# A change to a kernel

A Trainium2 kernel in Tile for eight cores. Each change is traced through the code before it is run; then its result is given, and at the end why.

## The inputs

From the reference program:

~~~python
kernel_name = 'mk_flamingo_gated_d1_seqx_r4_3ae2ac'
~~~

The reference program's inputs, by name, type and shape, before any split over the cores:

~~~text
x: bfloat16 [8, 512, 256]
ctx_1024: bfloat16 [8, 512, 256]
g_xattn: bfloat16 [1]
g_ffn: bfloat16 [1]
L0_xattn_Wq: bfloat16 [256, 256]
L0_xattn_bq: bfloat16 [256]
L0_xattn_Wk: bfloat16 [256, 256]
L0_xattn_bk: bfloat16 [256]
L0_xattn_Wv: bfloat16 [256, 256]
L0_xattn_bv: bfloat16 [256]
L0_xattn_Wo: bfloat16 [256, 256]
L0_xattn_bo: bfloat16 [256]
L0_ffn_clip_x: bfloat16 [1]
L0_ffn_clip_down: bfloat16 [1]
L0_ffn_w_gate: bfloat16 [704, 256]
L0_ffn_w_up: bfloat16 [704, 256]
L0_ffn_w_down: bfloat16 [256, 704]
~~~

## The kernel

This version passes the check below.

~~~python
import contextlib
import ml_dtypes
import numpy as np
import concourse.bass as bass
import concourse.tile as tile
from concourse import mybir
from concourse.libnrt import CoreAddress, get_dma_mask_from_physical, logical_to_physical_core_id
F32 = mybir.dt.float32
BF16 = mybir.dt.bfloat16
F16 = mybir.dt.float16
ALU = mybir.AluOpType
ACT = mybir.ActivationFunctionType
AX = mybir.AxisListType
ENG = mybir.EngineType
MAGIC = 12582912.0
C16 = 1536.0
ALL = ("core_a", "core_b", "hbm")
GRP = [list(range(8))]
def input_shard_spec():
    return {"x": (None, ALL, None), "ctx_1024": (None, ALL, None)}
def kernel(tc, ins, outs):
    nc = tc.nc
    out = outs[0]
    x, ctx = ins["x"], ins["ctx_1024"]
    V, S, G, T = nc.vector, nc.scalar, nc.gpsimd, nc.tensor
    cm = np.zeros((128, 132), np.float32)
    p = np.arange(128)
    cm[:, :128] = np.eye(128)
    cm[:, 128] = (p % 32) < 16
    cm[:, 129] = (p % 32) >= 16
    cm[:, 130] = -cm[:, 129]
    cdram = nc.inline_tensor(cm)
    bdram = nc.inline_tensor(np.eye(128).astype(ml_dtypes.bfloat16))
    es = contextlib.ExitStack()
    with es:
        cp = es.enter_context(tc.sbuf_pool(name="const", bufs=1))
        wp = es.enter_context(tc.sbuf_pool(name="work", bufs=1))
        ps = es.enter_context(tc.psum_pool(name="ps", bufs=1))
        cx = cp.tile([128, 4, 256], BF16, name="cx")
        xt = cp.tile([128, 4, 256], BF16, name="xt")
        identb = cp.tile([128, 128], BF16, name="identb")
        cst = cp.tile([128, 132], F32, name="cst")
        w_sb = {n: cp.tile([128, 2, 256], BF16, name="w" + n) for n in ("Wq", "Wk", "Wv", "Wo")}
        def ld_w(eng, n):
            eng.dma_start(out=w_sb[n][:], in_=ins["L0_xattn_" + n][:, :].rearrange("(c p) n -> p c n", p=128))
        nc.sync.dma_start(out=cx[:], in_=ctx[:, :, :].flatten().rearrange("(t p d) -> p t d", p=128, d=256))
        nc.scalar.dma_start(out=identb[:], in_=bdram[:])
        ld_w(nc.sync, "Wk")
        nc.sync.dma_start(out=xt[:], in_=x[:, :, :].flatten().rearrange("(t p d) -> p t d", p=128, d=256))
        nc.sync.dma_start(out=cst[:], in_=cdram[:])
        ld_w(nc.sync, "Wq")
        ld_w(nc.sync, "Wv")
        wgu = cp.tile([128, 2, 6, 256], BF16, name="wgu")
        wd = cp.tile([128, 2, 704], BF16, name="wd")
        for i, n in enumerate(("L0_ffn_w_gate", "L0_ffn_w_up")):
            nc.sync.dma_start(out=wgu[:, i, 0:5, :], in_=ins[n][0:640, :].rearrange("(c p) d -> p c d", p=128))
            nc.sync.dma_start(out=wgu[0:64, i, 5, :], in_=ins[n][640:704, :])
        nc.sync.dma_start(out=wd[:], in_=ins["L0_ffn_w_down"][:, :].rearrange("(c p) i -> p c i", p=128))
        ld_w(nc.sync, "Wo")
        bq3 = cp.tile([1, 3, 256], BF16, name="bq3")
        nc.scalar.dma_start(out=bq3[:, 1, :], in_=ins["L0_xattn_bk"][:].unsqueeze(0))
        nc.scalar.dma_start(out=bq3[:, 0, :], in_=ins["L0_xattn_bq"][:].unsqueeze(0))
        bo = cp.tile([128, 256], BF16, name="bo")
        sc4 = cp.tile([128, 4], BF16, name="sc4")
        identf = cst[:, :128]
        identh = cp.tile([128, 128], F16, name="identh")
        one1 = cp.tile([1, 64], BF16, name="one1")
        ones16 = cp.tile([128, 1], F16, name="ones16")
        negc = cp.tile([128, 1], F32, name="negc")
        mhalf = cp.tile([128, 4], F32, name="mhalf")
        c16 = cp.tile([128, 1], F32, name="c16")
        dummy = cp.tile([128, 1], F32, name="dummy")
        Qbd = wp.tile([128, 4, 8, 4, 64], F16, name="Qbd")
        wkd = cp.tile([128, 2, 16, 2, 16], BF16, name="wkd")
        wqd = cp.tile([128, 2, 16, 2, 16], BF16, name="wqd")
        bqkd = cp.tile([1, 2, 16, 2, 16], BF16, name="bqkd")
        bqkf = cp.tile([128, 2, 4], F32, name="bqkf")
        front = wp.tile([128, 8192], F16, name="front", tag="E3")
        mKA = front[:, 0:1024].rearrange("p (i k q b) -> p i k q b", i=16, k=2, q=4)
        mKB = front[:, 1024:2048].rearrange("p (i k q b) -> p i k q b", i=16, k=2, q=4)
        xnT = front[:, 2048:4096].rearrange("p (a c t) -> p a c t", a=2, c=2)
        mV = front[0:64, 4096:6144].rearrange("p (b d) -> p b d", b=8)
        KA = wp.tile([128, 8, 16, 2, 4, 8], F16, name="KA")
        KB = wp.tile([128, 8, 16, 2, 4, 8], F16, name="KB")
        Vs = wp.tile([128, 4, 8, 256], F16, name="Vs")
        def dup_w(dst, n, eng):
            for d in range(2):
                eng.tensor_copy(out=dst[:, :, :, d, :], in_=w_sb[n][:].rearrange("p c (h d) -> p c h d", d=16))
        def ln_stats(src, nm):
            st = wp.tile([128, 4, 6], F32, name="st" + nm)
            mv = wp.tile([128, 4, 2], F32, name="mv" + nm)
            ve = wp.tile([128, 4], F32, name="ve" + nm)
            rs = wp.tile([128, 4], F32, name="rs" + nm)
            def one(t):
                V.bn_stats(out=st[:, t, :], in_=src[:, t, :])
                V.bn_aggr(out=mv[:, t, :], in_=st[:, t, :])
                V.tensor_scalar(out=ve[:, t:t + 1], in0=mv[:, t, 1:2], scalar1=1e-5, scalar2=None, op0=ALU.add)
                G.tensor_tensor(out=rs[:, t:t + 1], in0=ve[:, t:t + 1], in1=mhalf[:, t:t + 1], op=ALU.pow)
            return mv, rs, one
        with tc.manual_schedule(engines={ENG.PE, ENG.Activation, ENG.DVE, ENG.Pool}):
            wz = cp.tile([128, 512], BF16, name="wz")
            def warm(n):
                pw = ps.tile([128, 512], F32, name="pw", tag="m", bufs=4)
                for _ in range(n):
                    T.matmul(pw[:], lhsT=wz[:, 0:128], rhs=wz[:], start=True, stop=True)
            V.memset(wz[:], 0.0)
            G.memset(negc[:], -3.0)
            G.memset(one1[:], 1.0)
            G.memset(ones16[:], 1.0)
            S.activation(out=dummy[:], in_=negc[:], func=ACT.Exp)
            V.memset(Qbd[:, 0:3], 0.0)
            nc.gpsimd.dma_start(out=bq3[:, 2, :], in_=ins["L0_xattn_bv"][:].unsqueeze(0))
            for i, n in enumerate(("g_xattn", "g_ffn", "L0_ffn_clip_x", "L0_ffn_clip_down")):
                nc.gpsimd.dma_start(out=sc4[:, i:i + 1], in_=ins[n][:].partition_broadcast(128))
            nc.gpsimd.dma_start(out=bo[:], in_=ins["L0_xattn_bo"][:].partition_broadcast(128))
            G.memset(mhalf[:], -0.5)
            G.memset(Qbd[:, 3], 0.0)
            G.memset(c16[:], C16)
            warm(7)
            cT = wp.tile([128, 2, 512], BF16, name="cT")
            ptc = []
            for dc in range(2):
                pt = ps.tile([128, 512], BF16, name="ptc", tag="m", bufs=4)
                for t in range(4):
                    T.transpose(pt[:, t * 128:(t + 1) * 128], cx[:, t, dc * 128:(dc + 1) * 128], identb[:])
                ptc.append(pt)
            dup_w(wkd, "Wk", V)
            S.copy(out=cT[:, 0], in_=ptc[0][:])
            V.tensor_copy(out=cT[:, 1], in_=ptc[1][:])
            for d in range(2):
                V.tensor_copy(out=bqkd[:, :, :, d, :], in_=bq3[:, 0:2].rearrange("p c (h d) -> p c h d", d=16))
            pb0 = ps.tile([128, 2, 4], F32, name="pb0", tag="sc", bufs=2)
            for i in range(2):
                for qd in range(4):
                    T.matmul(pb0[:, i, qd:qd + 1], lhsT=bqkd[:, i, qd * 4:qd * 4 + 4].rearrange("p a b c -> p (a b c)"), rhs=one1[:, 0:1], start=True, stop=True)
            V.tensor_copy(out=bqkf[:], in_=pb0[:])
            st1 = wp.tile([128, 4, 6], F32, name="st1")
            mv = wp.tile([128, 4, 2], F32, name="mv1")
            ve1 = wp.tile([128, 4], F32, name="ve1")
            rs = wp.tile([128, 4], F32, name="rs1")
            for t in range(4):
                V.bn_stats(out=st1[:, t, :], in_=xt[:, t, :])
            for t in range(4):
                V.bn_aggr(out=mv[:, t, :], in_=st1[:, t, :])
            V.tensor_scalar(out=ve1[:], in0=mv[:, :, 1], scalar1=1e-5, scalar2=None, op0=ALU.add)
            for t in range(4):
                G.tensor_tensor(out=rs[:, t:t + 1], in0=ve1[:, t:t + 1], in1=mhalf[:, t:t + 1], op=ALU.pow)
            bqs = cp.tile([128, 4], F32, name="bqs")
            for qd in range(4):
                pk = ps.tile([128, 8, 2, 2, 16], F32, name="pk", tag="m", bufs=4)
                for dc in range(2):
                    T.matmul(pk[:], lhsT=wkd[:, dc, qd * 4:qd * 4 + 4].rearrange("p a b c -> p (a b c)"), rhs=cT[:, dc, :], start=dc == 0, stop=dc == 1)
                for kp, m_ in enumerate((mKA, mKB)):
                    S.activation(out=m_[:, :, :, qd, :].rearrange("p i k b -> p b k i"), in_=pk[:, :, kp], func=ACT.Identity, bias=bqkf[:, 1, qd:qd + 1])
            V.tensor_scalar(out=bqs[:], in0=bqkf[:, 0, :], scalar1=0.25, scalar2=None, op0=ALU.mult)
            ccm = tc.collective(replica_groups=GRP, shared_outs=[KA[:], KB[:], Vs[:]], sems=3)
            cc = ccm.__enter__()
            flat = "p r i k q b -> p r (i k q b)"
            for K_, m_, sem in ((KA, mKA, cc.sems[0]), (KB, mKB, cc.sems[1])):
                inc = cc.remote_dma_broadcast_einops(K_[:].rearrange(flat), m_.rearrange("p i k q b -> p (i k q b)"), remote_sem=sem, repeat="R p f -> S p R f")
                cc.wait_inc(sem, inc, acquire=[K_[:]])
            xn = wp.tile([128, 4, 256], F32, name="xn")
            for t in range(4):
                V.tensor_scalar(out=xn[:, t, :], in0=xt[:, t, :], scalar1=mv[:, t, 0:1], scalar2=rs[:, t:t + 1],
                                op0=ALU.subtract, op1=ALU.mult)
            dup_w(wqd, "Wq", G)
            warm(3)
            pts = [ps.tile([128, 512], F32, name="pt", tag="m", bufs=4) for dc in range(2)]
            for t in range(4):
                for dc in range(2):
                    T.transpose(pts[dc][:, t * 128:(t + 1) * 128], xn[:, t, dc * 128:(dc + 1) * 128], identf)
            for dc in range(2):
                S.copy(out=xnT[:, 0, dc, :], in_=pts[dc][:])
                V.tensor_tensor(out=xnT[:, 1, dc, :], in0=pts[dc][:], in1=xnT[:, 0, dc, :], op=ALU.subtract)
            warm(2)
            V.tensor_copy(out=identh[:], in_=identf)
            th = cp.tile([128, 4], F32, name="th")
            S.activation(out=th[:, 0:2], in_=sc4[:, 0:2], func=ACT.Tanh)
            S.activation(out=th[:, 2:4], in_=sc4[:, 2:4], func=ACT.Tanh, scale=0.5)
            pqs = []
            for qd in range(4):
                pq = ps.tile([128, 512], F32, name="pq", tag="m", bufs=4)
                n = 0
                for hl in range(2):
                    for dc in range(2):
                        T.matmul(pq[:], lhsT=wqd[:, dc, qd * 4:qd * 4 + 4].rearrange("p a b c -> p (a b c)"), rhs=xnT[:, hl, dc, :], start=n == 0, stop=n == 3)
                        n += 1
                pqs.append(pq)
            def q1(qd):
                qh = front[:, 6144 + 512 * (qd % 2):6656 + 512 * (qd % 2)]
                tq_ = wp.tile([128, 512], F32, name="qt", tag="qf", bufs=2)
                S.activation(out=qh, in_=pqs[qd][:], func=ACT.Identity, scale=0.25, bias=bqs[:, qd:qd + 1])
                G.tensor_scalar(out=tq_[:], in0=qh, scalar1=cst[:, 130:131], scalar2=bqs[:, qd:qd + 1], op0=ALU.mult, op1=ALU.add)
                return tq_
            def q2(qd, tq_):
                qs = front[:, 7168 + 512 * (qd % 2):7680 + 512 * (qd % 2)]
                V.scalar_tensor_tensor(out=qs, in0=pqs[qd][:], scalar=0.25, in1=tq_[:], op0=ALU.mult, op1=ALU.add)
                for hh in range(4):
                    o = Qbd[32 * hh:32 * hh + 32, qd, :, hh, :]
                    i_ = qs[32 * hh:32 * hh + 32, :].rearrange("p (b q) -> p b q", b=8)
                    if hh == 3:
                        S.copy(out=o, in_=i_)
                    else:
                        (G if hh == 2 else V).tensor_copy(out=o, in_=i_)
            t0_ = q1(0)
            t1_ = q1(1)
            q2(0, t0_)
            t0_ = q1(2)
            q2(1, t1_)
            t1_ = q1(3)
            q2(2, t0_)
            q2(3, t1_)
            def vproj(b):
                pv = ps.tile([64, 256], F32, name="pv", tag="m", bufs=4)
                for dc in range(2):
                    T.matmul(pv[:], lhsT=cT[:, dc, b * 64:b * 64 + 64], rhs=w_sb["Wv"][:, dc, :], start=dc == 0, stop=False)
                T.matmul(pv[:], lhsT=one1[:], rhs=bq3[:, 2, :], start=False, stop=True)
                V.tensor_copy(out=mV[:, b, :], in_=pv[:])
            def vsend():
                inc = 0
                for kc in range(4):
                    inc += cc.remote_dma_broadcast_einops(Vs[:, kc].rearrange("p b d -> p (b d)"), mV[kc * 16:kc * 16 + 16].rearrange("p b d -> p (b d)"),
                                                          remote_sem=cc.sems[2], repeat="R p f -> S (R p) f")
                cc.wait_inc(cc.sems[2], inc, acquire=[Vs[:]])
                ccm.__exit__(None, None, None)
            sg = cp.tile([128, 2], F32, name="sg")
            V.tensor_scalar(out=sg[:], in0=th[:, 2:4], scalar1=1.0, scalar2=0.5 / 127.0, op0=ALU.add, op1=ALU.mult)
            def kview(kc, qd, b):
                return (KA, KB)[kc // 2][:, :, :, kc % 2, qd, b].rearrange("p r i -> p (r i)")
            E = [wp.tile([128, 8, 1024], F16, name=f"E{kc}") for kc in range(4)]
            rr = wp.tile([128, 4, 64], F32, name="rr")
            rb = wp.tile([128, 4, 1, 64], F16, name="rb")
            am = wp.tile([128, 14], F32, name="am")
            ainv = wp.tile([128, 14], F32, name="ainv")
            wo_par = cp.tile([128, 2, 2, 256], BF16, name="wo_par")
            xb = wp.tile([128, 4, 256], F32, name="xb")
            pS = {}
            def scores(s):
                kc, b = divmod(s, 8)
                pe = ps.tile([128, 1024], F32, name="pe", tag="sc", bufs=2)
                for qd in range(4):
                    if s == 0:
                        warm(4 if qd < 2 else 3)
                    T.matmul(pe[:, qd * 256:(qd + 1) * 256], lhsT=kview(kc, qd, b),
                             rhs=Qbd[:, qd, b].rearrange("p a q -> p (a q)"), start=True, stop=True)
                S.activation(out=E[kc][:, b], in_=pe[:], func=ACT.Exp, bias=negc[:])
            def pre(eng, kc, b):
                pp = wp.tile([128, 1024], F16, name="pp", bufs=2)
                eng.tensor_tensor(out=pp[:], in0=E[kc][:, b], in1=E[kc][:, b + 1], op=ALU.add)
                return pp[:]
            def sums(kc, src, first=False, last=False):
                if first:
                    pS[kc] = ps.tile([128, 64], F32, name="pS", tag="m", bufs=4)
                for g in range(16):
                    T.matmul(pS[kc][:], lhsT=identh[:], rhs=src[:, g * 64:(g + 1) * 64], start=first and g == 0, stop=last and g == 15)
            def recips(kc):
                V.reciprocal(out=rr[:, kc], in_=pS[kc][:])
                V.tensor_scalar(out=rb[:, kc, 0, :], in0=rr[:, kc], scalar1=512.0, scalar2=None, op0=ALU.mult)
            def mult(eng, kc, b):
                ev = E[kc][:, b].rearrange("p (g q) -> p g q", q=64)
                eng.tensor_tensor(out=ev, in0=ev, in1=rb[:, kc].to_broadcast([128, 16, 64]), op=ALU.mult)
            okh = wp.tile([128, 4, 64], F16, name="okh")
            bad = wp.tile([1, 1], mybir.dt.int32, name="bad")
            def guard(k0, k1):
                V.tensor_scalar(out=okh[:, k0:k1], in0=rr[:, k0:k1], scalar1=1.0 / 6.0e4, scalar2=None, op0=ALU.is_ge)
                V.scalar_tensor_tensor(out=okh[:, k0:k1], in0=rr[:, k0:k1], scalar=50.0, in1=okh[:, k0:k1], op0=ALU.is_le, op1=ALU.mult)
            def wquant(i, c):
                if i < 2:
                    tq = wp.tile([128, 256], F16, name="tq", bufs=2)
                    src, sc = wgu[:, i, c, :], ainv[:, i * 6 + c:i * 6 + c + 1]
                else:
                    tq = wp.tile([128, 704], F16, name="tq2")
                    src, sc = wd[:, c, :], ainv[:, 12 + c:13 + c]
                G.tensor_scalar(out=tq[:], in0=src, scalar1=sc, scalar2=C16, op0=ALU.mult, op1=ALU.add)
                G.tensor_scalar(out=src, in0=tq[:], scalar1=1.0, scalar2=-C16, op0=ALU.mult, op1=ALU.add)
            def xbias(t):
                if t == 0:
                    G.tensor_scalar(out=xb[:, 3, :], in0=bo[:], scalar1=th[:, 0:1], scalar2=None, op0=ALU.mult)
                G.tensor_tensor(out=xb[:, t, :], in0=xb[:, 3, :], in1=xt[:, t, :], op=ALU.add)
            wjobs = [("x", 0), ("x", 1), ("x", 2), ("x", 3)] + [(i, c) for i in range(2) for c in range(6)] + [(2, 0), (2, 1)]
            pend = {}
            for s in range(32):
                kc, b = divmod(s, 8)
                scores(s)
                if s in (0, 1, 2, 3, 4, 7, 11, 12):
                    vproj((0, 1, 2, 3, 4, 7, 11, 12).index(s))
                if kc < 3:
                    if b == 5:
                        sums(kc, pend[kc, 0], first=True)
                    elif b == 6:
                        sums(kc, pend[kc, 2])
                else:
                    if b == 4:
                        sums(3, E[3][:, 0], first=True)
                    elif b == 5:
                        sums(3, E[3][:, 1])
                    elif b == 6:
                        sums(3, pend[3, 2])
                    elif b == 7:
                        sums(3, E[3][:, 4])
                        sums(3, E[3][:, 5])
                if kc and b == 0:
                    sums(kc - 1, pend[kc - 1, 4])
                elif kc and b == 1:
                    sums(kc - 1, E[kc - 1][:, 6])
                elif kc and b == 2:
                    sums(kc - 1, E[kc - 1][:, 7], last=True)
                if b == 4:
                    pend[kc, 2] = pre(V, kc, 2)
                if b == 6 and kc < 3:
                    pend[kc, 4] = pre(V, kc, 4)
                if kc and b == 3:
                    recips(kc - 1)
                if kc == 3 and b >= 3:
                    for m in ((0, 1), (2, 3), (4,), (5, 6), (7,))[b - 3]:
                        mult(V, 2, m)
                elif s >= 11 and s < 27:
                    k_, m = divmod(s - 11, 8)
                    mult(V, k_, m)
                if s in (5, 7):
                    i = s // 7
                    V.tensor_reduce(out=am[:, i * 6:i * 6 + 6], in_=wgu[:, i], axis=AX.X, op=ALU.max, apply_absolute_value=True)
                elif s == 8:
                    V.tensor_reduce(out=am[:, 12:14], in_=wd[:], axis=AX.X, op=ALU.max, apply_absolute_value=True)
                    V.tensor_scalar(out=am[:], in0=am[:], scalar1=1e-30, scalar2=1.0 / 127.0, op0=ALU.max, op1=ALU.mult)
                    V.reciprocal(out=ainv[:], in_=am[:])
                elif s == 9:
                    for par in range(2):
                        V.tensor_scalar(out=wo_par[:, par], in0=w_sb["Wo"][:], scalar1=cst[:, 128 + par:129 + par], scalar2=None, op0=ALU.mult)
                if s == 1:
                    G.memset(wgu[64:128, :, 5, :], 0.0)
                if s == 13:
                    vsend()
                if b == 2 and kc < 3:
                    pend[kc, 0] = pre(G, kc, 0)
                elif wjobs and (s >= 9 or s >= 4 and wjobs[0][0] == "x"):
                    j = wjobs.pop(0)
                    xbias(j[1]) if j[0] == "x" else wquant(*j)
            assert not wjobs, wjobs
            wguT = wp.tile([128, 2, 2, 768], BF16, name="wguT")
            wdT = wp.tile([128, 6, 256], BF16, name="wdT")
            def wguT_make(i):
                pt = ps.tile([128, 2, 1024], BF16, name="ptw", tag="sc", bufs=2)
                for dc in range(2):
                    for c in range(6):
                        T.transpose(pt[:, dc, c * 128:(c + 1) * 128], wgu[:, i, c, dc * 128:(dc + 1) * 128], identb[:])
                S.copy(out=wguT[:, i], in_=pt[:, :, 0:768])
            def wdT_make(ic):
                n = 128 if ic < 5 else 64
                pt = ps.tile([128, 256], BF16, name="ptd", tag="m", bufs=4)
                for c in range(2):
                    T.transpose(pt[:n, c * 128:(c + 1) * 128], wd[:, c, ic * 128:ic * 128 + n], identb[:])
                S.copy(out=wdT[:n, ic, :], in_=pt[:n, :])
            sums(3, E[3][:, 6])
            sums(3, E[3][:, 7], last=True)
            recips(3)
            po2 = [ps.tile([128, 2, 2, 2, 64], F32, name="po", tag="m", bufs=4) for _ in range(4)]
            def av(kc, b):
                po = po2[b // 2]
                for half in range(2):
                    for j in range(4):
                        hp = half * 4 + j
                        T.matmul(po[32 * j:32 * j + 32, half, :, b % 2, :], lhsT=Vs[:, kc, b, 32 * hp:32 * hp + 32],
                                 rhs=E[kc][:, b, hp * 128:hp * 128 + 128],
                                 start=kc == 0 and b % 2 == 0 and half == 0,
                                 stop=kc == 3 and b % 2 == 1 and half == 1, tile_position=(0, 32 * j))
            for kc in range(3):
                for b in range(8):
                    av(kc, b)
            for b in range(3):
                mult(V, 3, b)
            guard(0, 4)
            pf = ps.tile([1, 256], F32, name="pf", tag="sc", bufs=2)
            T.matmul(pf[:], lhsT=ones16[:], rhs=okh[:].rearrange("p a q -> p (a q)"), start=True, stop=True)
            mult(V, 3, 3)
            mult(V, 3, 4)
            okc = wp.tile([1, 1], F32, name="okc")
            V.tensor_reduce(out=okc[:], in_=pf[:], axis=AX.X, op=ALU.min)
            V.tensor_scalar(out=bad[:], in0=okc[:], scalar1=1000.0, scalar2=None, op0=ALU.is_lt)
            mult(V, 3, 5)
            mult(V, 3, 6)
            mult(G, 3, 7)
            OT = wp.tile([128, 2, 4, 2, 2, 128], F16, name="OT")
            x1 = wp.tile([128, 4, 256], F32, name="x1")
            xn2 = wp.tile([128, 4, 256], F32, name="xn2", tag="xn")
            mx4 = wp.tile([128, 4], F32, name="mx4")
            nmr = wp.tile([128, 4], F32, name="nmr")
            mv2, rs2, one2 = ln_stats(x1, "2")
            py = {}
            px2 = {}
            def o_evac(bp):
                pin = po2[bp][:].rearrange("p h r b q -> p (h r b q)")
                oh = OT[:, 0, bp].rearrange("p h r q -> p (h r q)")
                ol = OT[:, 1, bp].rearrange("p h r q -> p (h r q)")
                S.activation(out=oh, in_=pin, func=ACT.Copy, scale=1.0 / 512)
                V.scalar_tensor_tensor(out=ol, in0=pin, scalar=1.0 / 512, in1=oh, op0=ALU.mult, op1=ALU.subtract)
            def wo(bp):
                pt = ps.tile([128, 256], F32, name="py", tag="sc" if bp < 2 else "m", bufs=2 if bp < 2 else 4)
                py[bp] = pt[:]
                n = 0
                for hl in range(2):
                    for half in range(2):
                        for par in range(2):
                            T.matmul(py[bp], lhsT=OT[:, hl, bp, half, par, :], rhs=wo_par[:, par, half, :],
                                     start=n == 0, stop=n == 7)
                            n += 1
            def ln2a(t):
                V.scalar_tensor_tensor(out=x1[:, t, :], in0=py[t], scalar=th[:, 0:1], in1=xb[:, t, :], op0=ALU.mult, op1=ALU.add)
                one2(t)
            def ln2b(t):
                V.scalar_tensor_tensor(out=nmr[:, t:t + 1], in0=mv2[:, t, 0:1], scalar=-1.0, in1=rs2[:, t:t + 1], op0=ALU.mult, op1=ALU.mult)
                S.activation(out=xn2[:, t, :], in_=x1[:, t, :], func=ACT.Identity, scale=rs2[:, t:t + 1], bias=nmr[:, t:t + 1])
                V.tensor_reduce(out=mx4[:, t:t + 1], in_=xn2[:, t, :], axis=AX.X, op=ALU.max, apply_absolute_value=True)
                for dc in range(2):
                    if t == 0:
                        px2[dc] = ps.tile([128, 512], F32, name="px2", tag="m", bufs=4)
                    T.transpose(px2[dc][:, t * 128:(t + 1) * 128], xn2[:, t, dc * 128:(dc + 1) * 128], identf)
            for b in range(8):
                av(3, b)
            def exact_softmax():
                mx2 = wp.tile([128, 2, 64], F32, name="mx2", tag="cT")
                mxp, mxa = mx2[:, 0], mx2[:, 1]
                sd = xn2
                for kc in range(4):
                    for rnd in range(2):
                        for b in range(8):
                            pe = ps.tile([128, 1024], F32, name="pe", tag="sc", bufs=2)
                            for qd in range(4):
                                T.matmul(pe[:, qd * 256:(qd + 1) * 256], lhsT=kview(kc, qd, b),
                                         rhs=Qbd[:, qd, b].rearrange("p a q -> p (a q)"), start=True, stop=True)
                            if rnd == 0:
                                V.tensor_reduce(out=mxp if b else mxa, in_=pe[:].rearrange("p (g q) -> p q g", q=64), axis=AX.X, op=ALU.max)
                                if b:
                                    V.tensor_tensor(out=mxa, in0=mxa, in1=mxp, op=ALU.max)
                            else:
                                V.tensor_tensor(out=sd[:].rearrange("p t (g q) -> p (t g) q", q=64), in0=pe[:].rearrange("p (g q) -> p g q", q=64),
                                                in1=mxa.unsqueeze(1).to_broadcast([128, 16, 64]), op=ALU.subtract)
                                S.activation(out=E[kc][:, b], in_=sd[:].rearrange("p t d -> p (t d)"), func=ACT.Exp)
                    V.tensor_reduce(out=mxp, in_=E[kc][:].rearrange("p b (g q) -> p q b g", q=64), axis=AX.XY, op=ALU.add)
                    V.reciprocal(out=rr[:, kc], in_=mxp)
                    V.tensor_scalar(out=rb[:, kc, 0, :], in0=rr[:, kc], scalar1=512.0, scalar2=None, op0=ALU.mult)
                    for b in range(8):
                        mult(V, kc, b)
                for kc in range(4):
                    for b in range(8):
                        av(kc, b)
            flag = nc.values_load(bad[:], engines=(ENG.PE, ENG.Activation, ENG.DVE), min_val=0, max_val=1)
            with tc.If(flag > 0):
                exact_softmax()
            o_evac(0)
            o_evac(1)
            o_evac(2)
            wo(0)
            wo(1)
            wo(2)
            ln2a(0)
            o_evac(3)
            wo(3)
            ln2a(1)
            ln2b(0)
            ln2a(2)
            ln2b(1)
            wguT_make(0)
            ln2a(3)
            ln2b(2)
            ln2b(3)
            wguT_make(1)
            S.activation(out=dummy[:], in_=negc[:], func=ACT.Silu)
            warm(2)
            def allmax(part, n, nm):
                g8 = wp.tile([128, 8, n], F32, name="g8" + nm)
                with tc.collective(replica_groups=GRP, shared_outs=[g8[:]], sems=1) as cc:
                    (recv,) = cc.sems
                    inc = cc.remote_dma_broadcast_einops(g8[:], part, remote_sem=recv, repeat="R p f -> S p R f")
                    cc.wait_inc(recv, inc, acquire=[g8[:]])
                m1 = wp.tile([128, 1], F32, name="m1" + nm)
                V.tensor_reduce(out=m1[:], in_=g8[:].rearrange("p r f -> p (r f)"), axis=AX.X, op=ALU.max)
                pm = ps.tile([128, 128], F32, name="pm" + nm, tag="m", bufs=4)
                T.matmul(pm[:], lhsT=m1[:].to_broadcast([128, 128]), rhs=identf, start=True, stop=True)
                m2 = wp.tile([128, 1], F32, name="m2" + nm)
                V.tensor_reduce(out=m2[:], in_=pm[:], axis=AX.X, op=ALU.max)
                return m2
            gx = allmax(mx4[:], 4, "x")
            eva = wp.tile([128, 4, 8, 256], BF16, name="eva", tag="KA")
            ev = [eva[:, t] for t in range(4)]
            G.memset(eva[:].rearrange("p t r d -> p (t r d)").bitcast(F32), 0.0)
            sx = wp.tile([128, 1], F32, name="sx")
            V.tensor_scalar(out=sx[:], in0=gx[:], scalar1=1e-30, scalar2=sg[:, 0:1], op0=ALU.max, op1=ALU.mult)
            isx = wp.tile([128, 1], F32, name="isx")
            V.reciprocal(out=isx[:], in_=sx[:])
            xq = [wp.tile([128, 512], F16, name=f"xq{dc}") for dc in range(2)]
            warm(4)
            def clip(v):
                V.tensor_scalar(out=v, in0=v, scalar1=C16 + 127, scalar2=C16 - 128, op0=ALU.min, op1=ALU.max)
            def unmagic(v, eng):
                eng.tensor_scalar(out=v, in0=v, scalar1=C16, scalar2=None, op0=ALU.subtract)
            S.activation(out=xq[1][:], in_=px2[1][:], func=ACT.Identity, scale=isx[:], bias=c16[:])
            V.tensor_scalar(out=xq[0][:], in0=px2[0][:], scalar1=isx[:], scalar2=C16, op0=ALU.mult, op1=ALU.add)
            for dc in range(2):
                clip(xq[dc][:])
                unmagic(xq[dc][:], V)
            sgu = wp.tile([128, 12], F32, name="sgu")
            V.tensor_scalar(out=sgu[:], in0=am[:, 0:12], scalar1=sx[:], scalar2=None, op0=ALU.mult)
            h = wp.tile([128, 6, 512], F32, name="h", tag="E1")
            hm = wp.tile([128, 6], F32, name="hm")
            G.memset(hm[:], 0.0)
            G.memset(h[64:128, 5, :], 0.0)
            swdB = wp.tile([128, 256], F32, name="swdB")
            for ic in range(6):
                n = 128 if ic < 5 else 64
                if ic % 2 == 0:
                    pgt = ps.tile([128, 2, 512], F32, name="pg", tag="sc", bufs=2)
                    pg = [pgt[:, 0, :], pgt[:, 1, :]]
                else:
                    pg = [ps.tile([128, 512], F32, name="pgm", tag="m", bufs=4)[:] for _ in range(2)]
                for i in range(2):
                    for dc in range(2):
                        T.matmul(pg[i][:n, :], lhsT=wguT[:, i, dc, ic * 128:ic * 128 + n], rhs=xq[dc][:], start=dc == 0, stop=dc == 1)
                sl = wp.tile([128, 512], F32, name="sl", tag="qf", bufs=2)
                S.activation(out=sl[:n], in_=pg[0][:n, :], func=ACT.Silu, scale=sgu[:n, ic:ic + 1])
                if ic in (1, 3):
                    us = wp.tile([128, 512], F32, name="us", tag="pp", bufs=2)
                    S.activation(out=us[:n], in_=pg[1][:n, :], func=ACT.Copy, scale=sgu[:n, 6 + ic:7 + ic])
                    G.tensor_tensor(out=h[:n, ic, :], in0=us[:n], in1=sl[:n], op=ALU.mult)
                else:
                    V.scalar_tensor_tensor(out=h[:n, ic, :], in0=pg[1][:n, :], scalar=sgu[:n, 6 + ic:7 + ic], in1=sl[:n],
                                           op0=ALU.mult, op1=ALU.mult)
                for k in {0: (0,), 2: (2, 1), 4: (4, 3), 5: (5,)}.get(ic, ()):
                    m = 128 if k < 5 else 64
                    V.tensor_reduce(out=hm[:m, k:k + 1], in_=h[:m, k, :], axis=AX.X, op=ALU.max, apply_absolute_value=True)
            pb = ps.tile([128, 256], F32, name="pb", tag="m", bufs=4)
            for c in range(2):
                T.matmul(pb[:, c * 128:(c + 1) * 128], lhsT=am[:, 12 + c:13 + c].to_broadcast([128, 128]), rhs=identf, start=True, stop=True)
            for ic in range(6):
                wdT_make(ic)
            gh = allmax(hm[:], 6, "h")
            warm(5)
            sh = wp.tile([128, 1], F32, name="sh")
            V.tensor_scalar(out=sh[:], in0=gh[:], scalar1=1e-30, scalar2=sg[:, 1:2], op0=ALU.max, op1=ALU.mult)
            ish = wp.tile([128, 1], F32, name="ish")
            V.reciprocal(out=ish[:], in_=sh[:])
            V.tensor_scalar(out=swdB[:], in0=pb[:], scalar1=th[:, 1:2], scalar2=sh[:], op0=ALU.mult, op1=ALU.mult)
            mine = [wp.tile([128, 256], BF16, name=f"mine{t}", tag=("tq2", "cT", "xq0", "xq1")[t]) for t in range(4)]
            hqa = wp.tile([128, 4, 6, 128], F16, name="hqa", tag="E2")
            hqs = [hqa[:, t] for t in range(4)]
            def hq1(t):
                hv = h[:, :, t * 128:(t + 1) * 128]
                if t == 0:
                    V.tensor_scalar(out=hqs[t], in0=hv, scalar1=ish[:], scalar2=C16, op0=ALU.mult, op1=ALU.add)
                else:
                    S.activation(out=hqs[t], in_=hv, func=ACT.Identity, scale=ish[:], bias=c16[:])
            def hq2(t):
                clip(hqs[t])
                unmagic(hqs[t], V)
                pd = ps.tile([128, 256], F32, name="pd", tag="m", bufs=4)
                for ic in range(6):
                    n = 128 if ic < 5 else 64
                    T.matmul(pd[:], lhsT=hqs[t][:n, ic, :], rhs=wdT[:n, ic, :], start=ic == 0, stop=ic == 5)
                return pd
            def fin(t, pd):
                td = wp.tile([128, 256], F32, name="td", bufs=2)
                V.tensor_tensor(out=td[:], in0=pd[:], in1=swdB[:], op=ALU.mult)
                V.tensor_tensor(out=mine[t][:], in0=td[:], in1=x1[:, t, :], op=ALU.add)
            for t in range(4):
                hq1(t)
            pds = {}
            pds[0] = hq2(0)
            pds[1] = hq2(1)
            fin(0, pds[0])
            pds[2] = hq2(2)
            fin(1, pds[1])
            pds[3] = hq2(3)
            fin(2, pds[2])
            fin(3, pds[3])
        with tc.collective(replica_groups=GRP, shared_outs=[eva[:]], sems=4) as cc:
            for arm in tc.SwitchCoreId([ENG.Pool], n=128):
                rank = arm.logical % 8
                phys = [logical_to_physical_core_id(arm.logical - rank + r, arm.node_id_4) for r in range(8)]
                root = CoreAddress.from_physical(phys[0])
                if rank:
                    mask = get_dma_mask_from_physical(int(arm) % 128, phys[0])
                    for t in range(4):
                        cc.remote_dma(ev[t][:, rank, :], mine[t][:], remote_sem=cc.sems[t], pid=root.pnc, routing_id=root.rid, dma_engine_mask=mask)
                else:
                    cc.wait_entry_barrier(synchronizes=[eva[:]])
                    inc = sum(bin(get_dma_mask_from_physical(phys[r], phys[0])).count("1") for r in range(1, 8))
                    for t in range(4):
                        cc.wait_inc(cc.sems[t], inc, acquire=[ev[t]])
        ov = out[:, :, :].rearrange("(t c) (r q) d -> c t q r d", c=2, r=8)
        for t in range(4):
            for c in range(2):
                eng = nc.sync if c else nc.scalar
                eng.dma_start(out=ov[c, t, :, 0], in_=mine[t][64 * c:64 * c + 64, :])
                eng.dma_start(out=ov[c, t, :, 1:8], in_=ev[t][64 * c:64 * c + 64, 1:8, :])
~~~

## The check

Each version is built for the chip and then run in the instruction-level simulator with its race detector on. The run must end, and the outputs must be finite and agree with the reference within bounds. A version can fail by a data race, a semaphore race, a deadlock, NaN or inf, wrong values, a read of memory that it has not written, or a refusal by the build. The simulator fills memory that was never written with NaN and refuses most reads of bytes that still belong to an earlier tile. Tile gives a tile its slot at its first write; tiles of one tag take their slots in the order in which the code first writes them, while other ready work may be reordered; a deadlock over slots is found when the kernel is built. The race detector takes semaphore waits and drains, with what follows from them, as order. Queue order serves between TensorE's matmuls and transposes, except in the row-tile case below; on another engine it does not order a compute instruction's write after an earlier compute instruction's read, whatever the distance. It also counts as data races, when nothing orders them, two engines on one PSUM bank and 32-partition quadrant, reads included; two matmuls from different row tiles of one tiling mode into one bank and quadrant; and two Pool instructions in which different Q7 cores both read or both write the same 16 partitions, the cores being counted from each operand's start partition. A wait on an engine's compute instruction covers its earlier compute instructions. Most reads of SBUF or PSUM bytes last written under another tensor's name are refused, padding included.

## Change 1, to the kernel above

~~~diff
--- before.py
+++ after.py
@@ -418,33 +418,47 @@
             for b in range(8):
                 av(3, b)
             def exact_softmax():
-                mx2 = wp.tile([128, 2, 64], F32, name="mx2", tag="cT")
-                mxp, mxa = mx2[:, 0], mx2[:, 1]
+                mx5 = wp.tile([128, 5, 64], F32, name="mx5", tag="cT")
+                mxp = mx5[:, 4]
                 sd = xn2
+                def rescore(kc, b):
+                    pe = ps.tile([128, 1024], F32, name="pe", tag="sc", bufs=2)
+                    for qd in range(4):
+                        T.matmul(pe[:, qd * 256:(qd + 1) * 256],
+                                 lhsT=(KA, KB)[kc // 2][:, :, :, kc % 2, qd, bass.ds(b, 1)].rearrange("p r i o -> p (r i o)"),
+                                 rhs=Qbd[:, qd, bass.ds(b, 1)].rearrange("p o a q -> p (o a q)"), start=True, stop=True)
+                    return pe
+                V.memset(mx5[:], -3.0e38)
+                with tc.For_i(0, 8, hint_engines=()) as b:
+                    for kc in range(4):
+                        pe = rescore(kc, b)
+                        V.tensor_reduce(out=mxp, in_=pe[:].rearrange("p (g q) -> p q g", q=64), axis=AX.X, op=ALU.max)
+                        V.tensor_tensor(out=mx5[:, kc], in0=mx5[:, kc], in1=mxp, op=ALU.max)
+                with tc.For_i(0, 8, hint_engines=()) as b:
+                    for kc in range(4):
+                        pe = rescore(kc, b)
+                        V.tensor_tensor(out=sd[:].rearrange("p t (g q) -> p (t g) q", q=64), in0=pe[:].rearrange("p (g q) -> p g q", q=64),
+                                        in1=mx5[:, kc].unsqueeze(1).to_broadcast([128, 16, 64]), op=ALU.subtract)
+                        S.activation(out=E[kc][:, bass.ds(b, 1)].rearrange("p o f -> p (o f)"), in_=sd[:].rearrange("p t d -> p (t d)"), func=ACT.Exp)
                 for kc in range(4):
-                    for rnd in range(2):
-                        for b in range(8):
-                            pe = ps.tile([128, 1024], F32, name="pe", tag="sc", bufs=2)
-                            for qd in range(4):
-                                T.matmul(pe[:, qd * 256:(qd + 1) * 256], lhsT=kview(kc, qd, b),
-                                         rhs=Qbd[:, qd, b].rearrange("p a q -> p (a q)"), start=True, stop=True)
-                            if rnd == 0:
-                                V.tensor_reduce(out=mxp if b else mxa, in_=pe[:].rearrange("p (g q) -> p q g", q=64), axis=AX.X, op=ALU.max)
-                                if b:
-                                    V.tensor_tensor(out=mxa, in0=mxa, in1=mxp, op=ALU.max)
-                            else:
-                                V.tensor_tensor(out=sd[:].rearrange("p t (g q) -> p (t g) q", q=64), in0=pe[:].rearrange("p (g q) -> p g q", q=64),
-                                                in1=mxa.unsqueeze(1).to_broadcast([128, 16, 64]), op=ALU.subtract)
-                                S.activation(out=E[kc][:, b], in_=sd[:].rearrange("p t d -> p (t d)"), func=ACT.Exp)
                     V.tensor_reduce(out=mxp, in_=E[kc][:].rearrange("p b (g q) -> p q b g", q=64), axis=AX.XY, op=ALU.add)
                     V.reciprocal(out=rr[:, kc], in_=mxp)
                     V.tensor_scalar(out=rb[:, kc, 0, :], in0=rr[:, kc], scalar1=512.0, scalar2=None, op0=ALU.mult)
-                    for b in range(8):
-                        mult(V, kc, b)
-                for kc in range(4):
-                    for b in range(8):
-                        av(kc, b)
-            flag = nc.values_load(bad[:], engines=(ENG.PE, ENG.Activation, ENG.DVE), min_val=0, max_val=1)
+                    e_ = E[kc][:].rearrange("p b (g q) -> p (b g) q", q=64)
+                    V.tensor_tensor(out=e_, in0=e_, in1=rb[:, kc].to_broadcast([128, 128, 64]), op=ALU.mult)
+                osb = KA[:].rearrange("p r i k q b -> p (r i k q b)").bitcast(F32)[:, 0:2048].rearrange("p (b h r q) -> p b h r q", b=8, h=2, r=2)
+                with tc.For_i(0, 8, hint_engines=()) as b:
+                    pd = ps.tile([128, 2, 512], F32, name="pe", tag="sc", bufs=2)
+                    for half in range(2):
+                        for kc in range(4):
+                            T.matmul(pd[:, half, :], lhsT=Vs[:, kc, bass.ds(b, 1), half * 128:half * 128 + 128].rearrange("p o d -> p (o d)"),
+                                     rhs=E[kc][:, bass.ds(b, 1), half * 512:half * 512 + 512].rearrange("p o f -> p (o f)"), start=kc == 0, stop=kc == 3)
+                        for j in range(4):
+                            V.tensor_copy(out=osb[32 * j:32 * j + 32, bass.ds(b, 1), half].rearrange("p o r q -> p (o r q)"), in_=pd[32 * j:32 * j + 32, half, j * 128:j * 128 + 128])
+                for bp in range(4):
+                    for half in range(2):
+                        V.tensor_copy(out=po2[bp][:, half].rearrange("p r b q -> p b r q"), in_=osb[:, 2 * bp:2 * bp + 2, half])
+            flag = nc.values_load(bad[:])
             with tc.If(flag > 0):
                 exact_softmax()
             o_evac(0)
~~~

### Trace

1. Hunks in order.
 - `mx2` [128,2,64] becomes `mx5` [128,5,64] F32, same tag `cT`. Rows 0..3 hold the max per kc and row 4 is scratch `mxp`.
 - `rescore(kc, b)` writes a `pe` tile (tag `sc`, 2 bufs) with runtime `bass.ds(b, 1)` offsets into KA, KB and Qbd.
 - Two `tc.For_i(0, 8, ...)` loops replace the unrolled max and exp rounds.
 - The eight `mult` calls per kc become one multiply over the whole of E[kc].
 - `osb` is an F32 view of KA's bytes. A third loop computes AV into `pd` (tag `sc`), copies its diagonal blocks into `osb`, and V then writes `po2`. This replaces the `av` calls.
 - `values_load(bad[:])` loses its engine list and bounds.

2. Which part executes? `bad` is 1 only if a column of `okh` sums to less than 1000/1000: `ones16` sums 128 partitions over 256 columns, so `pf` is at most 128. The test is `scalar1=1000.0, op0=ALU.is_lt` on `okc`, the minimum of `pf`. Even with every `okh` equal to 1, `pf` is 128, and 128 < 1000 gives bad = 1. That needs care: does `okh` hold 1 when good? `is_ge` yields 1 or 0, then `(rr is_le 50) * okh` yields 1 or 0, and `ones16` is memset to 1.0. So `pf` is at most 128 and `bad` is always 1.

3. Consequence of step 2: on the printed lines `flag > 0` holds on every input, so the exact branch executes in the simulator, before and after the change. Every line of the branch must therefore be right at run time.

4. `mx5`: 5*64*4 = 1280 B, against 2048 B for `cT` ([128,2,512] BF16), so the slot does not grow. `V.memset(mx5[:], -3.0e38)` writes all five rows before the first read. The last reader of `cT` is `vproj` at s=12, long before. The value is finite in fp32.

5. Max loop, b=0: for kc=0 four matmuls write `pe` columns 0..1023, two banks, each matmul 256 columns with `start=True`. Matmuls qd=0 and qd=1 share a bank, and the second clears the first's bits, not its data; nothing accumulates, so it is harmless. V reduces over g into `mxp`, then takes max(mx5[:, kc], mxp). kc=1 uses the other slot, and kc=2 waits for the reduce of kc=0. At b=4 and b=7 the same happens with offsets 4 and 7; `ds(7,1)` stays inside 8. All 8 values enter the max, like the old `mxa`.

6. Index views. KA is [128,8,16,2,4,8]; fixing k and q and taking `ds(b,1)` leaves r (stride 1024), i (stride 64), o (size 1). r and i merge, since 16*64 = 1024, giving 128 columns as in `kview`. Qbd gives o, a, q contiguous, 256 columns. For Vs, o has size 1 and d is 128 contiguous; for E, o has size 1 and f is 512 contiguous. Merging a size-1 axis loses no address, though the builder's handling of it is not printed.

7. Exp loop: `sd` = xn2, 4*256 = 1024 F32, viewed as 16 groups by 64. `pe` minus `mx5[:, kc]` broadcast is at most 0, so Exp lies in (0,1] and does not overflow fp16. `sd` is single-buffered: S reads it and V rewrites it for the next kc, a WAR that Tile tracks by access history, while the back edge drains and barriers all engines. Could the first write of `sd` inside a loop upset its slot? Its previous holder `xn` was last read by the early transposes to `identf`, so the slot is free; no printed line blocks it.

8. Sums: V reduces E[kc] over b and g. Each column has at least one 1 among its 128 terms, since `mx5` is the max of the same recomputed scores, so the reciprocal is finite. `rb` is 512 times it, at most 512 in fp16. `e_` is [128,128,64] because (b g) merges with 1024 = 16*64, and `rb[:, kc]` is [128,1,64] broadcast to that shape. One in-place op replaces eight with the same elements in the same places.

9. `osb`: KA has 8192 F16 per partition = 16384 B = 4096 F32; the first 2048 are b*h*r*q = 8*2*2*64. KB is untouched. KA's last reads are in the exp loop, on PE, before the V copies. Could a peer still write KA? `cc.wait_inc(sem, inc, acquire=[K_[:]])` precedes this, so all arrivals are in. The later `eva` takes tag `KA` and now waits for the V reads of `osb` too; its `G.memset` follows the If in code.

10. AV loop, b=0, half=0: kc 0..3 accumulate [128,512] with start at kc=0 and stop at kc=3, in bank 0 of `pd`; half=1 uses bank 1. `pd` is [128,2,512] F32 = 4096 B, equal to `pe`. Rows are Vs columns half*128 + 32j + d and columns E half*512 + j*128 + (r q). Block j therefore has head pair hp = half*4 + j, the same pair as in `av`. V reads bank 0 while PE may write bank 1: distinct banks. The four copies start at partition 32j on both sides and are 128 wide. After b=7 all of `osb[:, 0:8]` on 128 partitions is written.

11. `po2` from V: `po2[bp][:, half]` is (r b q), viewed as b r q, 256 F32 words, legal for VectorE into PSUM. b = 2bp and 2bp+1 match `b // 2` and `b % 2`. Each half is covered, 512 of 512 columns. VectorE writes do not touch the accumulate bits, and no later matmul accumulates onto these tiles: `o_evac` only reads. The earlier `av(3, b)` matmuls write the same tiles on PE, and Tile orders that pair.

12. Engines of the flag: the loops' back edges involve all engines, so Pool and SP must enter the branch as well. The removed engine list named PE, Activation and DVE; the new call names none. Pool's earlier `mult(G, 3, 7)` needs only `rb`, and V's `bad` waits for nothing from Pool after it, so no cycle forms. The `sc` queue runs `pf`, then `pe`s, then `pd`s, then `py`, each releasing after its V reads; at most two are live.

13. Loop semaphore resets inside an If rest on Tile, whose full barrier precedes the reset; the collectives of `allmax` open after the If, the previous one is closed. A peer running ahead into `allmax` would signal that collective's own semaphores; how they are kept from the resets is not printed.

14. Weighing: indices, slots, banks and lifetimes all agree with the old branch's result. The riskiest new access is `osb` over KA, closed by the KA `wait_inc` and by the exp loop ending in a full barrier before the copies. Remaining doubt lies with the builder's treatment of loops inside an If and of register-offset operands. The forecast is a pass.

Verdict before the run: it passes the check (chance of passing: 69 in 100).

### Result

The version passed the check.

## Why change 1 passed

A near version deadlocked:

~~~text
concourse.bass_interp.DeadlockException: Deadlock detected!
Tile osb_1446 (needed by I-1447, BassTileLoopBlock from kernel.py::450) is waiting for a slot of tag 'KA' of pool 'work' (bufs=1); all of that tag's slots are held by KA_146.
If the tiles on a line above must be live at the same time, raise bufs= for their tag or give some of them another tag.
Core 0, ins I-1471, InstTensorCopy from kernel.py::460 deadlocked waiting for instruction I-1462, InstTensorCopy from kernel.py::457 to complete in instruction I-1471
Core 0, ins I-1471, InstTensorCopy from kernel.py::460 deadlocked waiting for instruction I-1459, InstTensorCopy from kernel.py::457 to complete in instruction I-1471
[cut]
~~~

From that version to this one:

~~~diff
--- before.py
+++ after.py
@@ -447,5 +447,5 @@
                     e_ = E[kc][:].rearrange("p b (g q) -> p (b g) q", q=64)
                     V.tensor_tensor(out=e_, in0=e_, in1=rb[:, kc].to_broadcast([128, 128, 64]), op=ALU.mult)
-                osb = wp.tile([128, 8, 2, 2, 64], F32, name="osb", tag="KA")
+                osb = KA[:].rearrange("p r i k q b -> p (r i k q b)").bitcast(F32)[:, 0:2048].rearrange("p (b h r q) -> p b h r q", b=8, h=2, r=2)
                 with tc.For_i(0, 8, hint_engines=()) as b:
                     pd = ps.tile([128, 2, 512], F32, name="pe", tag="sc", bufs=2)
~~~

The most fragile place is the storage for `osb`. The AV loop must hold its results until `po2` is rewritten, and it does so in KA's bytes: `osb = KA[:].rearrange(...).bitcast(F32)[:, 0:2048]`. KA has 8*16*2*4*8 = 8192 F16, 16384 B, or 4096 F32, so 2048 fit. As a view, `osb` needs no slot and keeps KA's name. `rescore` reads KA for the last time in the exp loop, and Tile tracks the later V writes against those PE reads.

The near version made `osb` a new tile of tag `"KA"` in the `bufs=1` pool. The message names it: `osb_1446`, needed by loop block I-1447, waits for a slot held by `KA_146`. KA is made outside `tc.If` but read inside it by `rescore`. The If is scheduled as one discrete unit, so KA's release likely cannot come before it ends, while the loop wanting the slot is inside. The copies I-1459 and I-1462 then likely never ran, and I-1471 waits for them. `mx5` takes tag `cT` in the same branch safely: cT's last reader is `vproj` at s=12, before the If.

The rule, from the message with release placement inferred: a slot whose holder was written before the branch and is used in it is not free to a new tile there. Tiles made inside the branch and used only there, such as `pe` and `pd` of tag `sc`, do pass their slots on within it.

On a chip. No chip run of this version is shown, and a pass in the simulator leaves that open.

The trace in hindsight. The forecast was right. Step 9 decided it: `osb` is a view of KA, sized correctly, written after KA's last reads. It asked about remote arrivals and about the later `eva`, but not whether a new tile of tag `KA` could get the slot inside the If, the risk the near run shows.

Step 2, "less than 1000/1000": the threshold is 1000, as the step's later words use; `pf` is at most 128, so `bad` is always 1. Step 12, "needs only `rb`": `mult(G, 3, 7)` also reads and writes `E[3][:, 7]`.

The pass settles, for the builder and simulator, the doubts of steps 6 and 14: size-1 merges, register-offset operands, and loops inside the If. It also bears out step 12 on the flag without an engine list. How peers' signals are kept from the loop resets, which step 13 left open, is still not printed; this run reported no fault there.

To carry over. When a branch under `tc.If` needs scratch, check whether the tile holding the chosen tag's slot was written before the branch and is itself used inside it; if so, a new tile of that tag may find no slot, whereas a view of the dead bytes needs none.
